# A change to a kernel

A Trainium2 kernel in raw Bass for eight cores. Each change is traced through the code before it is run; then its result is given, and at the end why.

## The inputs

From the reference program:

~~~python
kernel_name = 'mk_seq_postln_d1_jaxref_1024_22cbdc'
def setup_inputs(seed: int = 0):
    np.random.seed(seed)
    _w = jnp.asarray
    def _L0_attn_setup():
        import jax, jax.numpy as jnp
        import numpy as np
        DIM = 1024
        NUM_HEADS = 16
        NUM_GROUPS = 8
        def grouped_linear(x, w, b):
            B, N, Cin = x.shape
            G = w.shape[0]
            xg = x.reshape(B, N, G, Cin // G)
            out = jnp.einsum('bngi,gio->bngo', xg, w)
            out = out.reshape(B, N, -1)
            if b is not None:
                out = out + b
            return out
        key = jax.random.key(seed)
        k1, k2, k3, k4 = jax.random.split(key, 4)
        G = NUM_GROUPS
        x = jax.random.normal(k1, (2, 2048, DIM), dtype=jnp.float32)
        w_qkv = jax.random.normal(k2, (G, DIM // G, 3 * DIM // G), dtype=jnp.float32) * (DIM // G) ** (-0.5)
        w_proj = jax.random.normal(k3, (G, DIM // G, DIM // G), dtype=jnp.float32) * (DIM // G) ** (-0.5)
        b_proj = jax.random.normal(k4, (DIM,), dtype=jnp.float32) * 0.02
        return {'x': x, 'w_qkv': w_qkv, 'w_proj': w_proj, 'b_proj': b_proj}
    _L0_attn_in = _L0_attn_setup()
    def _L0_ffn_setup():
        import jax, jax.numpy as jnp
        import numpy as np
        HIDDEN = 1024
        INNER = 4096
        def _weight_quant(w):
            scale = 1.0 / jnp.clip(jnp.mean(jnp.abs(w)), 1e-05)
            wq = jnp.clip(jnp.round(w * scale), -1.0, 1.0) / scale
            return w + jax.lax.stop_gradient(wq - w)
        def _act_quant(x):
            scale = 127.0 / jnp.clip(jnp.max(jnp.abs(x), axis=-1, keepdims=True), 1e-05)
            xq = jnp.clip(jnp.round(x * scale), -128.0, 127.0) / scale
            return x + jax.lax.stop_gradient(xq - x)
        def _bitlinear(x, w):
            return jnp.einsum('bsi,oi->bso', _act_quant(x), _weight_quant(w))
        key = jax.random.key(seed)
        k0, k1, k2, k3 = jax.random.split(key, 4)
        x = jax.random.normal(k0, (4, 2048, HIDDEN), dtype=jnp.float32)
        w_gate = jax.random.normal(k1, (INNER, HIDDEN), dtype=jnp.float32) / np.sqrt(HIDDEN)
        w_up = jax.random.normal(k2, (INNER, HIDDEN), dtype=jnp.float32) / np.sqrt(HIDDEN)
        w_down = jax.random.normal(k3, (HIDDEN, INNER), dtype=jnp.float32) / np.sqrt(INNER)
        return {'x': x, 'w_gate': w_gate, 'w_up': w_up, 'w_down': w_down}
    _L0_ffn_in = _L0_ffn_setup()
    _d = {
        "L0_attn_x": _L0_attn_in["x"],
        "L0_attn_w_qkv": _L0_attn_in["w_qkv"],
        "L0_attn_w_proj": _L0_attn_in["w_proj"],
        "L0_attn_b_proj": _L0_attn_in["b_proj"],
        "L0_ffn_w_gate": _L0_ffn_in["w_gate"],
        "L0_ffn_w_up": _L0_ffn_in["w_up"],
        "L0_ffn_w_down": _L0_ffn_in["w_down"],
    }
    _x0 = _d["L0_attn_x"]
    _d["L0_attn_x"] = jax.random.normal(jax.random.fold_in(jax.random.key(seed), 1), (8, 2048, 1024), dtype=_x0.dtype)
    del _x0
    return _d
~~~

## The kernel

This version passes the check below. Parts that the changes do not touch are left out, as marked.

~~~python
import contextlib
from collections import deque
import numpy as np
import concourse.bass as bass
import concourse.mybir as mybir
from concourse.bass_utils import run_bass_kernel_spmd
F32 = mybir.dt.float32
BF16 = mybir.dt.bfloat16
# ... lines 9 to 14 stand in the diff
C0 = 16.0
EPS = 1e-5
RND = 1536.0
BASE = 16512
LIMIT = 229344
class Sem:
    def __init__(self, ctx, nc, name):
# ... lines 22 to 24 left out
    def tok(self):
        return (self, self.n)
class Queue:
    def __init__(self, sem, attach):
        self.sem = sem
# ... lines 30 to 34 left out
        for tok in after:
# ... lines 36 to 44 left out
    def do(self, fn, *after, tick=True):
        need = self._needed(after)
        last = None
        if need and self.attach:
            last = need.pop()
        for s, v in need:
            self.ops.append((None, s.handle, v, None))
        if tick:
            self.sem.n += 1
        self.ops.append((fn, last, self.sem.handle if tick else None, 1))
        return (self.sem, self.sem.n) if tick else None
    def dma(self, sem, out, in_, *after, accum=None, transpose=False):
        for s, v in self._needed(after):
            self.ops.append((None, s.handle, v, None))
        sem.n += 16
        if transpose:
            fn = lambda e: e.dma_start_transpose(out, in_)
        elif accum is not None:
            fn = lambda e: e.dma_start(out, in_, accum_op=accum)
        else:
            fn = lambda e: e.dma_start(out, in_)
        self.ops.append((fn, None, sem.handle, 16))
        return (sem, sem.n)
# ... lines 68 to 70 left out
    def replay(self, e):
        for fn, a, b, n in self.ops:
# ... lines 73 to 76 left out
            if a is not None:
                ins.wait_op(a[0].handle, a[1], "sem-ge")
            if b is not None:
                ins.then_inc(b, n)
def build():
    nc = bass.Bass("TRN2", target_bir_lowering=False)
    ctx = contextlib.ExitStack()
    xT_d = nc.dram_tensor("xT", [8, 128, 2048], F32, kind="ExternalInput")
    x_d = nc.dram_tensor("x", [2048, 1024], F32, kind="ExternalInput")
    wqkv_d = nc.dram_tensor("wqkv", [128, 3072], F32, kind="ExternalInput")
    wproj_d = nc.dram_tensor("wproj", [128, 1024], F32, kind="ExternalInput")
    bproj_d = nc.dram_tensor("bproj", [1, 1024], F32, kind="ExternalInput")
    w_d = [nc.dram_tensor(n, [32, 128, 1024], F32, kind="ExternalInput")
           for n in ("wg", "wu", "wd")]
    y_d = nc.dram_tensor("y", [2048, 1024], F32, kind="ExternalOutput")
    k_s = nc.dram_tensor("k_s", [8, 128, 2048], BF16, kind="Internal")
    v_s = nc.dram_tensor("v_s", [8, 128, 3072], BF16, kind="Internal")
    q_s = nc.dram_tensor("q_s", [8, 128, 1024], BF16, kind="Internal")
    rd_s = nc.dram_tensor("rd_s", [32, 1024], F32, kind="Internal")
    at_s = nc.dram_tensor("at_s", [16, 128, 8, 128], BF16, kind="Internal")
    xp_s = nc.dram_tensor("xp_s", [2048, 1024], F32, kind="Internal")
    off = [BASE]
    def alloc(name, shape, dtype, at=None):
        nbytes = mybir.dt.size(dtype)
        for d in shape[1:]:
            nbytes *= d
        nbytes = (nbytes + 31) // 32 * 32
        if at is None:
            at = off[0]
# ... lines 106 to 127 stand in the diff
        xqT.append(t_)
        if i == 0:
            QS, _ = alloc("QS", [128, 2, 1024], BF16, at=o_)
    T_sb = [alloc(f"T{i}", [128, 512], F32)[0] for i in range(2)]
    h_sb, hh_sb, h_o = [], [], []
    for i in range(2):
        t_, o_ = alloc(f"h{i}", [128, 4096], BF16)
        h_sb.append(t_)
        hh_sb.append(alloc(f"hh{i}", [128, 4096], FP16, at=o_)[0])
        h_o.append(o_)
    wqkv_sb, _ = alloc("wqkv_sb", [128, 3072], BF16, at=h_o[0])
    hqT, hqT_o = [], []
    for i in range(2):
        t_, o_ = alloc(f"hqT{i}", [128, 32, 128], BF16)
        hqT.append(t_)
        hqT_o.append(o_)
    Y2, Y2_o = [], []
    for i in range(2):
        t_, o_ = alloc(f"Y2{i}", [128, 1024], F32)
# ... lines 147 to 153 stand in the diff
    wst, _ = alloc("wst", [128, 24], F32)
    lnA, _ = alloc("lnA", [128, 32], F32)
    lnB, _ = alloc("lnB", [128, 32], F32)
    tsc, _ = alloc("tsc", [128, 16], F32)
    csc, _ = alloc("csc", [128, 16], F32)
    sdc, _ = alloc("sdc", [128, 16], F32)
# ... lines 160 to 165 stand in the diff
    def bank(i, n=1, lo=0):
        return ps[:, 512 * i + lo: 512 * (i + n)]
    sems = {}
    def sem(name):
        if name not in sems:
            sems[name] = Sem(ctx, nc, name)
        return sems[name]
    pe = Queue(sem("pe"), False)
    act = Queue(sem("act"), True)
    dve = Queue(sem("dve"), True)
    pool = Queue(sem("pool"), True)
    sp = Queue(sem("sp"), False)
    free = {i: [] for i in range(8)}
    t_ones = pool.do(lambda e: e.memset(ones[:, :], 1.0))
# ... lines 180 to 274 stand in the diff
        while budget[0] > 0 and not wdone[0]:
            nxt = next(wgen, None)
# ... lines 277 to 285 stand in the diff
    qs_free = [None, None]
    def qkv_unit(p, what, j):
        c = {"q": p, "k": 8 + p, "v": 16 + p}[what]
        g, co = c // 3, (c % 3) * 128
        b = 6 + unit[0] % 2
# ... lines 291 to 297 stand in the diff
                    ps[:, 512 * b + 128 * i:512 * b + 128 * (i + 1)],
                    xT_sb[:, g, 512 * j + 128 * i:512 * j + 128 * (i + 1)], wt,
                    start=True, stop=True), *pre, tick=(i == 3))
            dst = V_sb[buf][:, 4 * j:4 * j + 4, :].rearrange(
                "p k (a c) -> p k a c", a=3)[:, :, 0:3:2, :]
            src = bank(b).rearrange("p (k a c) -> p k a c", k=4, a=2)
            t = dve.do(lambda e: e.tensor_copy(dst, src), tp, last_pv.get(p - 2), vst.get(p - 2))
            vt[(p, j)] = t
            if j == 3:
                vst[p] = pool.dma(sem(f"vst{p}"), v_s[p],
                                  V_sb[buf][:, :, :].rearrange("p k c -> p (k c)"), t, t_v1[buf])
        else:
            tp = pe.do(lambda e: e.matmul(bank(b), wt, xT_sb[:, g, 512 * j:512 * j + 512],
                                          start=True, stop=True), *pre)
            if what == "k":
                t = dve.do(lambda e: e.tensor_copy(K_sb[buf][:, 512 * j:512 * j + 512], bank(b)),
                           tp, last_st.get(p - 2), kst.get(p - 2))
                kt[(p, j)] = t
                if j == 3:
                    kst[p] = pool.dma(sem(f"kst{p}"), k_s[p], K_sb[buf][:, :], t)
            elif j < 2:
                t = dve.do(lambda e: e.tensor_copy(Q_sb[buf][:, 512 * j:512 * j + 512], bank(b)),
                           tp, last_st.get(p - 2))
                qt[(p, j)] = t
            else:
                t = dve.do(lambda e: e.tensor_copy(QS[:, buf, 512 * (j - 2):512 * (j - 1)], bank(b)),
                           tp, qs_free[buf])
                if j == 3:
                    qst[p] = pool.dma(sem(f"qst{p}"), q_s[p], QS[:, buf, :], t)
                    qs_free[buf] = qst[p]
        free[b] = [t]
        t_qkv_last[0] = tp
    def qkv_units(p):
        for j in range(4):
            yield p, "k", j
            if j < 2:
                yield p, "q", j
            yield p, "v", j
        yield p, "q", 2
        yield p, "q", 3
    def load_pair(P):
        buf, p = P % 2, P % 8
        t = pool.dma(sem(f"kl{buf}"), K_sb[buf][:, :], k_s[p], kst[p], kst.get(P - 2), last_st[P - 2])
        tq = pool.dma(sem(f"ql{buf}"), Q_sb[buf][:, :], q_s[p], qst[p], last_st[P - 2])
        tv = pool.dma(sem(f"vl{buf}"), V_sb[buf][:, :, :].rearrange("p k c -> p (k c)"), v_s[p],
                      vst[p], vst.get(P - 2), last_pv[P - 2])
        for j in range(4):
            kt[(P, j)] = t
            vt[(P, j)] = tv
        qt[(P, 0)] = qt[(P, 1)] = tq
# ... lines 348 to 360 stand in the diff
        return P, qc, kc
    def emit_st(i):
        P, qc, kc = step_of(i)
        buf = P % 2
        sb = 2 * (i % 2)
        pre = (exp_tok.get(i - 2), kt[(P, kc // 4)], qt[(P, qc)])
        for h in range(2):
            lo = 64 * h
            t = pe.do(lambda e, lo=lo, h=h: e.matmul(
                bank(sb + h), K_sb[buf][lo:lo + 64, 128 * kc:128 * kc + 128],
                Q_sb[buf][lo:lo + 64, 512 * qc:512 * qc + 512],
                start=True, stop=True, tile_position=(lo, 0)), *pre, tick=(h == 1))
# ... lines 373 to 380 stand in the diff
        buf = P % 2
        for h in range(2):
            pre = [exp_tok[i], vt[(P, kc // 4)], t_v1[buf]]
# ... lines 384 to 395 stand in the diff
        last_pv[P] = t
        if kc == 15:
            norm(2 * P + qc, td)
    def norm(u, td):
# ... lines 400 to 406 stand in the diff
        t1 = pool.dma(s, R8[b][64:128, 0:8], U[0:1, 512:1024].rearrange("r (q c) -> r q c", c=8))
        def recip():
            t2 = dve.do(lambda e: e.reciprocal(R8[b][:, 8:16], R8[b][:, 0:8]), t1, r8_tok[b])
# ... lines 410 to 424 stand in the diff
                ao_free[b] = t5
                at_tok[(p, qg)] = t5
            later.append((now[0] + 3, mult))
        later.append((now[0] + 3, recip))
    def run_later(force=False):
        again = True
        while again:
            again = False
            for n, (when, fn) in enumerate(later):
                if force or when <= now[0]:
                    later.pop(n)
                    fn()
# ... lines 437 to 459 stand in the diff
        while bg and left > 0:
            cost, fn = bg.popleft()
            left -= cost
            fn()
        bg_credit[0] = min(0.0, left)
    bg_credit = [0.0]
    xb_free = [[], []]
# ... lines 467 to 473 left out
    def load_tile(t):
        b = t % 2
        s = sem(f"xb{b}")
        t1 = pool.dma(s, XB[b][:, :], x_d[128 * t:128 * t + 128, :], *xb_free[b])
        xb_tok[t] = pool.dma(s, XB[b][:, :], bproj_d[0:1, :].broadcast_to([128, 1024]), t1,
                             accum=ALU.add)
    def load_at(t):
        b = t % 2
        atl_tok[t] = pool.dma(sem(f"atl{b}"), AT[b][:, :, :], at_s[t], at_free[b],
                              *[at_tok[(p, t // 4)] for p in range(8)])
# ... lines 484 to 490 left out
        for _ in range(3):
# ... lines 492 to 495 left out
    def ln_stats(ln, src, tok):
        box = {}
# ... lines 498 to 504 left out
    def proj_half(t, hf):
        b = t % 2
        bk = 6 + hf
        for j in range(4):
            g = 4 * hf + j
            tp = pe.do(lambda e, g=g, j=j: e.matmul(
# ... lines 511 to 514 left out
        td = dve.do(lambda e: e.tensor_tensor(XB[b][:, sl], bank(bk), XB[b][:, sl], ALU.add),
                    tp, xb_tok[t])
        free[bk] = [td]
        if hf == 0:
            ytok[0] = td
            return
        at_free[b] = tp
        y = XB[b]
        s0, s1, box = ln_stats(lnA, y, (ytok[0], td))
        bg.append((0.62, s0))
        bg.append((2.6, s1))
        def x0():
            box["x"] = dve.do(lambda e: e.tensor_scalar(y[:, :], y[:, :], lnA[:, 12:13], lnA[:, 14:15],
                                                        ALU.subtract, ALU.mult), box["t"])
            xp_tok[t] = sp.dma(sem(f"xps{b}"), xp_s[128 * t:128 * t + 128, :], y[:, :], box["x"])
        def x1():
            o = dve.do
            tt = o(lambda e: e.tensor_reduce(lnA[:, 16:17], y[:, :], AX.X, ALU.max,
# ... lines 533 to 541 stand in the diff
            tt = dve.do(lambda e: e.tensor_scalar(XQh[:, :], y[:, :], lnA[:, 19:20], RND,
                                                  ALU.mult, ALU.add), box["s"], xq_free[0])
            xb_free[b] = [tt, xp_tok[t]]
            tt = dve.do(lambda e: e.tensor_scalar(XQ[:, :], XQh[:, :], -RND, None, ALU.add), tt)
            xqT_tok[t] = sp.dma(sem(f"xqT{b}"), xqT[b][:, :, :], XQ[:, :], tt, xqT_free[b],
                                qs_free[0], qs_free[1], transpose=True)
            xq_free[0] = xqT_tok[t]
        bg.append((0.8, x0))
        bg.append((2.2, x1))
        bg.append((1.2, x2))
# ... lines 552 to 558 left out
    def gu_block(t, oc):
        b = t % 2
        gb, ub = pairs[pair_i[0] % len(pairs)]
# ... lines 562 to 564 left out
        T = T_sb[k]
# ... lines 566 to 568 left out
        for w, bk in ((0, gb), (1, ub)):
            for half in range(2):
                for ic in range(4 * half, 4 * half + 4):
                    pre = [xqT_tok[t], t_tern[(w, 8 * q + ic)]]
                    if ic == 0:
                        pre += free[bk]
                    tp = pe.do(lambda e, ic=ic, w=w, bk=bk: e.matmul(
# ... lines 576 to 579 left out
            if w == 0:
                ta = act.do(lambda e: e.activation(T[:, :], bank(gb), AF.Tanh, bias=0.0,
                                                   scale=tsc[:, t:t + 1]), tp, T_free[k], sc_tok[t])
# ... lines 583 to 585 left out
            else:
# ... lines 587 to 591 left out
                bg.append((0.7, lambda: hmax(t, oc, th)))
            yield
        if oc == 7:
            xqT_free[b] = tp
            bg.append((1.0, lambda: hscale(t)))
            for c in range(4):
                bg.append((0.75, lambda c=c: hquant(t, c)))
    h_alias = [[], []]
    hm_tok = {}
    def hmax(t, oc, th):
        hm_tok[t] = dve.do(lambda e: e.tensor_reduce(hm[:, 8 * (t % 2) + oc:8 * (t % 2) + oc + 1],
                                                     h_sb[t % 2][:, 512 * oc:512 * oc + 512],
                                                     AX.X, ALU.max, apply_absolute_value=True), th)
    hs_tok = {}
    def hscale(t):
# ... lines 607 to 616 stand in the diff
        sl = slice(1024 * c, 1024 * c + 1024)
        tt = dve.do(lambda e: e.tensor_scalar(hh_sb[b][:, sl], h_sb[b][:, sl], hm[:, 19:20], RND,
                                              ALU.mult, ALU.add), hs_tok[t])
        tt = dve.do(lambda e: e.tensor_scalar(h_sb[b][:, sl], hh_sb[b][:, sl], -RND, None, ALU.add), tt)
        alias = hqT_alias[b] if t < 2 else []
        tk = sp.dma(sem(f"hqT{b}{c}"), hqT[b][:, 8 * c:8 * c + 8, :], h_sb[b][:, sl], tt,
                    hqT_free[b], *alias, transpose=True)
        hq_tok[(t, c)] = tk
        h_free[b] = tk
        if c == 3:
            h_alias[b] = [hq_tok[(t, j)] for j in range(4)]
    hqT_alias = [[], []]
    y2_tok = {}
    y2_free = [[], []]
    y_tok = []
    def load_xp(t):
        b = t % 2
        y2_tok[t] = sp.dma(sem(f"y2l{b}"), Y2[b][:, :], xp_s[128 * t:128 * t + 128, :],
                           xp_tok[t], *y2_free[b])
    def down(t):
        b = t % 2
        pr = pairs[pair_i[0] % len(pairs)]
# ... lines 639 to 644 stand in the diff
            for jc in range(32):
                pre = [hq_tok[(t, jc // 8)], t_tern[(2, jc)]]
                if jc == 0:
                    pre += free[bk]
                tp = pe.do(lambda e, jc=jc, bk=bk, sl=sl: e.matmul(
                    bank(bk), hqT[b][:, jc, :], W_sb[2][:, jc, sl],
                    start=(jc == 0), stop=(jc == 31)), *pre, tick=(jc == 31))
                if jc % 4 == 3:
# ... lines 653 to 659 stand in the diff
        hqT_free[b] = tp
        s0, s1, box = ln_stats(lnB, Y, tds)
        def fin():
            tt = dve.do(lambda e: e.tensor_scalar(Y[:, :], Y[:, :], lnB[:, 12:13], lnB[:, 14:15],
                                                  ALU.subtract, ALU.mult), box["t"])
            tk = sp.dma(sem(f"yst{b}"), y_d[128 * t:128 * t + 128, :], Y[:, :], tt)
            y2_free[b] = [tk]
            y_tok.append(tk)
# ... lines 668 to 710 stand in the diff
        bgstep(1.0)
    seq = [("P", 1), ("GU", 0), ("P", 2), ("GU", 1), ("X", 0), ("D", 0)]
    for t in range(2, 7):
        seq += [("P", t + 1), ("GU", t), ("X", t - 1), ("D", t - 1)]
    seq += [("GU", 7), ("X", 6), ("D", 6), ("P", 8), ("X", 7), ("D", 7), ("P", 9), ("GU", 8)]
    for t in range(9, 15):
        seq += [("P", t + 1), ("GU", t), ("X", t - 1), ("D", t - 1)]
    seq += [("GU", 15), ("X", 14), ("D", 14), ("X", 15), ("D", 15)]
    n_q = 7 * 2 + 8 * 32 + 6 * 16
    rate = (NSTEP - ast[0]) / (n_q - 4.0)
# ... lines 721 to 745 stand in the diff
                    bgstep(1.0)
                pairs = [(6, 7), (0, 1), (2, 3), (4, 5)]
                load_at(8)
            proj_half(t, 0)
            tick(0.3)
            proj_half(t, 1)
            tick(0.3)
            if t + 1 < 16:
                load_tile(t + 1)
                if t + 1 != 8:
                    load_at(t + 1)
# ... lines 757 to 772 stand in the diff
                y2_free[t] = [stage_tok[t]]
            load_xp(t)
        else:
            while (t, 3) not in hq_tok:
                bgstep(1.0)
            for _ in down(t):
                tick(1.1)
    while bg:
        bgstep(1.0)
    sp.wait(*y_tok)
    with nc.Block() as block:
        @block.sync
        def _(e):
            sp.replay(e)
        @block.scalar
        def _(e):
            act.replay(e)
        @block.vector
        def _(e):
            dve.replay(e)
        @block.tensor
        def _(e):
            pe.replay(e)
        @block.gpsimd
        def _(e):
# ... lines 798 to 800 left out
def kernel(L0_attn_x, L0_attn_w_qkv, L0_attn_w_proj, L0_attn_b_proj,
# ... lines 802 to 805 left out
    xT = [np.ascontiguousarray(x[c].T).reshape(8, 128, 2048) for c in range(8)]
    wqkv = np.ascontiguousarray(f32(L0_attn_w_qkv).transpose(1, 0, 2)).reshape(128, 3072)
# ... lines 808 to 821 left out
~~~

## The check

Each version is built for the chip and then run in the instruction-level simulator with its race detector on. The run must end, and the outputs must be finite and agree with the reference within bounds. A version can fail by a data race, a semaphore race, a deadlock, NaN or inf, wrong values, a read of memory that it has not written, or a refusal by the build. The simulator fills memory that was never written with NaN and refuses most reads of bytes that still belong to an earlier tile. The race detector takes semaphore waits and drains, with what follows from them, as order. Queue order serves between TensorE's matmuls and transposes, except in the row-tile case below; on another engine it does not order a compute instruction's write after an earlier compute instruction's read, whatever the distance. It also counts as data races, when nothing orders them, two engines on one PSUM bank and 32-partition quadrant, reads included; two matmuls from different row tiles of one tiling mode into one bank and quadrant; and two Pool instructions in which different Q7 cores both read or both write the same 16 partitions, the cores being counted from each operand's start partition. A wait on an engine's compute instruction covers its earlier compute instructions. Most reads of SBUF or PSUM bytes last written under another tensor's name are refused, padding included.

## Change 1, to the kernel above

~~~diff
--- before.py
+++ after.py
@@ -9,6 +9,7 @@
 FP16 = mybir.dt.float16
 FP8 = mybir.dt.float8e4
 I32 = mybir.dt.int32
+I8 = mybir.dt.int8
 AF = mybir.ActivationFunctionType
 ALU = mybir.AluOpType
 AX = mybir.AxisListType
@@ -106,22 +107,27 @@
             off[0] = at + nbytes
         assert at + nbytes <= LIMIT, f"SBUF overflow: {name} {at + nbytes}"
         return nc.alloc_sbuf_tensor_at(name, list(shape), dtype, offset=at), at
-    W_sb = []
+    W_sb, W_o = [], []
     for n in ("wgq", "wuq", "wdq"):
         t_, wo = alloc(n, [128, 32, 1024], FP8)
         W_sb.append(t_)
+        W_o.append(wo)
     xT_sb, _ = alloc("xT_sb", [128, 8, 2048], BF16, at=wo)
     K_sb = [alloc(f"K{i}", [128, 2048], BF16)[0] for i in range(2)]
     V_sb = [alloc(f"V{i}", [128, 16, 192], BF16)[0] for i in range(2)]
     Q_sb = [alloc(f"Q{i}", [128, 1024], BF16)[0] for i in range(2)]
-    P_sb = [alloc(f"P{i}", [128, 1024], BF16)[0] for i in range(3)]
+    P_sb = [alloc(f"P{i}", [128, 1024], BF16)[0] for i in range(4)]
     AO = [alloc(f"AO{i}", [128, 512], BF16)[0] for i in range(2)]
     AT = [alloc(f"AT{i}", [128, 8, 128], BF16)[0] for i in range(2)]
     wproj_sb, _ = alloc("wproj_sb", [128, 1024], BF16)
-    XB = [alloc(f"XB{i}", [128, 1024], F32)[0] for i in range(2)]
+    XB, XB_o = [], []
+    for i in range(2):
+        t_, o_ = alloc(f"XB{i}", [128, 1024], F32)
+        XB.append(t_)
+        XB_o.append(o_)
     XQ, XQo = alloc("XQ", [128, 1024], BF16)
     XQh, _ = alloc("XQh", [128, 1024], FP16, at=XQo)
-    G1, _ = alloc("G1", [128, 1024], BF16)
+    G1 = [alloc(f"G1{i}", [128, 1024], I8)[0] for i in range(2)]
     xqT = []
     for i in range(2):
         t_, o_ = alloc(f"xqT{i}", [128, 8, 128], BF16)
@@ -147,7 +153,8 @@
         Y2.append(t_)
         Y2_o.append(o_)
     U_sb = [alloc(f"U{i}", [128, 1024], F32)[0] for i in range(2)]
-    RB = [alloc(f"RB{i}", [128, 512], F32)[0] for i in range(2)]
+    U_sb += [alloc(f"U{2 + i}", [128, 1024], F32, at=XB_o[i])[0] for i in range(2)]
+    RB = [alloc("RB", [128, 512], F32)[0]] * 2
     R8 = [alloc(f"R8{i}", [128, 16], F32)[0] for i in range(2)]
     ones, _ = alloc("ones", [128, 128], F32)
     asum, _ = alloc("asum", [128, 96], F32)
@@ -160,6 +167,7 @@
     hm, _ = alloc("hm", [128, 32], F32)
     stage_o = [Y2_o[0], Y2_o[1], hqT_o[1], hqT_o[1] + 4096,
                h_o[1], h_o[1] + 4096, hqT_o[0], hqT_o[0] + 4096]
+    stage_o += [W_o[1] + 4096 * i for i in range(8)]
     stage = [alloc(f"stage{i}", [128, 1024], F32, at=o)[0]
              for i, o in enumerate(stage_o)]
     ps = ctx.enter_context(nc.psum_tensor("ps", [128, 4096], F32))
@@ -180,95 +188,137 @@
     t_v1 = []
     for i in range(2):
         t_v1.append(pool.do(lambda e, i=i: e.memset(V_sb[i][:, :, 64:128], 1.0)))
-    t_wqkv = pool.dma(sem("wqkv"), wqkv_sb[:, :], wqkv_d[:, :])
-    t_xT = {}
-    for g in (0, 2, 5, 3, 6, 1, 4, 7):
-        t_xT[g] = pool.dma(sem(f"xT{g}"), xT_sb[:, g, :], xT_d[g])
+    stage_tok = [None] * 16
+    t_w, t_xT = {}, {}
+    def wcols(g, n=1):
+        return slice(384 * g, 384 * (g + n))
+    for n, (g, s_, lo) in enumerate(((2, 6, 0), (0, 6, 384), (5, 7, 0))):
+        t_w[g] = sp.dma(sem(f"w0{n}"), stage[s_][:, lo:lo + 384], wqkv_d[:, wcols(g)])
+    first = ((2, 0), (0, 0), (5, 0), (2, 1), (0, 1), (5, 1))
+    for n, (g, hf) in enumerate(first):
+        t_xT[(g, hf)] = sp.dma(sem(f"x0{n}"), stage[n][:, :], xT_d[g][:, 1024 * hf:1024 * hf + 1024])
+    for g, s_, lo in ((2, 6, 0), (0, 6, 384), (5, 7, 0)):
+        t_w[g] = act.do(lambda e, g=g, s_=s_, lo=lo: e.copy(
+            wqkv_sb[:, wcols(g)], stage[s_][:, lo:lo + 384]), t_w[g])
+        stage_tok[s_] = t_w[g]
+    t_first = t_xT[(5, 1)]
+    for n, (g, hf) in enumerate(first):
+        dst = xT_sb[:, g, 1024 * hf:1024 * hf + 1024]
+        if n in (0, 3, 4):
+            t_xT[(g, hf)] = act.do(lambda e, n=n, dst=dst: e.copy(dst, stage[n][:, :]), t_xT[(g, hf)])
+        else:
+            t_xT[(g, hf)] = dve.do(lambda e, n=n, dst=dst: e.tensor_copy(dst, stage[n][:, :]),
+                                   t_xT[(g, hf)])
+        stage_tok[n] = t_xT[(g, hf)]
+    for g, n in ((3, 2), (6, 2), (1, 1)):
+        t = pool.dma(sem(f"w1{g}"), wqkv_sb[:, wcols(g, n)], wqkv_d[:, wcols(g, n)], t_first)
+        for k in range(n):
+            t_w[g + k] = t
+    for g in (3, 6, 1, 4, 7):
+        t_xT[(g, 0)] = t_xT[(g, 1)] = pool.dma(sem(f"xT{g}"), xT_sb[:, g, :], xT_d[g])
     t_wproj = pool.dma(sem("wproj"), wproj_sb[:, :], wproj_d[:, :])
-    order = []
-    for w in (0, 1):
-        order += [("sum", w, k) for k in range(32)]
-    for q in range(4):
+    order = [("sum", 1, k, k % 8, True) for k in range(32)]
+    order += [("red", 1)]
+    order += [("sum", 0, k, k % 8, True) for k in range(16, 32)]
+    order += [("sum", 0, k, k, True) for k in range(16)]
+    order += [("red", 0), ("fin", 1), ("fin", 0)]
+    order += [("tern", 0, k, k, False) for k in range(16)]
+    order += [("tern", 1, k, k % 8, True) for k in range(16)]
+    for q in (2, 3):
         for w in (0, 1):
-            order += [("tern", w, 8 * q + j) for j in range(8)]
-    order += [("sum", 2, k) for k in range(32)]
-    order += [("tern", 2, k) for k in range(32)]
-    NFULL = 128
-    slot_of = [n % 8 if n < NFULL else (n - NFULL) % 4 for n in range(len(order))]
-    stage_tok = [None] * 8
+            order += [("tern", w, 8 * q + j, j, True) for j in range(8)]
+    order += [("sum", 2, k, k % 4, True) for k in range(32)]
+    order += [("red", 2), ("fin", 2)]
+    order += [("tern", 2, k, k % 4, True) for k in range(32)]
+    loads = [o for o in order if len(o) == 5 and o[4]]
     load_tok = {}
-    loads_out = [0]
-    t_tern = {}
-    t_stat = {}
-    g1_tok = [None]
+    n_load = [0]
+    t_tern, t_stat = {}, {}
+    t_red = {}
+    g1_tok = [None, None]
+    g1_n = [0]
     unit = [0]
     t_qkv_last = [None]
-    def load_more(upto):
-        while loads_out[0] < min(upto, len(order)):
-            n = loads_out[0]
-            kind, w, k = order[n]
-            s = slot_of[n]
-            load_tok[n] = sp.dma(sem(f"stg{s}"), stage[s][:, :], w_d[w][k],
-                                 stage_tok[s])
-            loads_out[0] += 1
-    def stats(w):
-        t = dve.do(lambda e: e.tensor_reduce(wst[:, 8 * w:8 * w + 1], asum[:, 32 * w:32 * w + 32],
-                                             AX.X, ALU.add), dve.sem.tok())
-        b = 6 + unit[0] % 2
-        unit[0] += 1
-        tp = pe.do(lambda e: e.matmul(ps[:, 512 * b:512 * b + 1], ones[:, :], wst[:, 8 * w:8 * w + 1],
-                                      start=True, stop=True), t, t_ones, *free[b])
-        t = dve.do(lambda e: e.tensor_scalar(wst[:, 8 * w + 1:8 * w + 2], ps[:, 512 * b:512 * b + 1],
-                                             1.0 / 4194304.0, 1e-5, ALU.mult, ALU.max), tp)
-        free[b] = [t]
-        dve.do(lambda e: e.tensor_scalar(wst[:, 8 * w + 2:8 * w + 3], wst[:, 8 * w + 1:8 * w + 2],
-                                         0.5, None, ALU.mult), t)
-        t = dve.do(lambda e: e.tensor_scalar(wst[:, 8 * w + 3:8 * w + 4], wst[:, 8 * w + 1:8 * w + 2],
-                                             -0.5, None, ALU.mult), t)
+    slot_user = [None] * 16
+    done_users = set()
+    def load_more():
+        while n_load[0] < len(loads):
+            o = loads[n_load[0]]
+            kind, w, k, s_, _ = o
+            if slot_user[s_] is not None and slot_user[s_] not in done_users:
+                return
+            load_tok[o] = sp.dma(sem(f"stg{s_}"), stage[s_][:, :], w_d[w][k], stage_tok[s_])
+            slot_user[s_] = ("tern", 0, k, s_, False) if kind == "sum" and w == 0 and k < 16 else o
+            n_load[0] += 1
+    def used(o, t):
+        stage_tok[o[3]] = t
+        done_users.add(o)
+        load_more()
+    def reduce_w(w):
+        t_red[w] = dve.do(lambda e: e.tensor_reduce(
+            wst[:, 8 * w:8 * w + 1], asum[:, 32 * w:32 * w + 32], AX.X, ALU.add), dve.sem.tok())
+        box = {}
+        def total():
+            b = 6 + unit[0] % 2
+            unit[0] += 1
+            t_red[w] = pe.do(lambda e: e.matmul(
+                ps[:, 512 * b:512 * b + 1], ones[:, :], wst[:, 8 * w:8 * w + 1],
+                start=True, stop=True), t_red[w], t_ones, *free[b])
+            t = dve.do(lambda e: e.tensor_scalar(wst[:, 8 * w + 1:8 * w + 2], ps[:, 512 * b:512 * b + 1],
+                                                 1.0 / 4194304.0, 1e-5, ALU.mult, ALU.max), t_red[w])
+            free[b] = [t]
+            t_stat[w] = dve.do(lambda e: e.reciprocal(wst[:, 8 * w + 2:8 * w + 3],
+                                                      wst[:, 8 * w + 1:8 * w + 2]), t)
+        later.append((now[0] + 4, total))
+    def final_w(w):
+        if w not in t_stat:
+            return False
+        t = t_stat[w]
         if w == 0:
-            t = dve.do(lambda e: e.tensor_scalar(wst[:, 4:5], wst[:, 1:2], 0.5 / 127.0, None, ALU.mult), t)
-        if w == 1:
-            t = dve.do(lambda e: e.tensor_scalar(wst[:, 12:13], wst[:, 9:10], wst[:, 1:2],
-                                                 0.5 / 16129.0, ALU.mult, ALU.mult), t)
+            dve.do(lambda e: e.tensor_scalar(wst[:, 4:5], wst[:, 1:2], 0.5 / 127.0, None, ALU.mult), t)
+            t_stat["c"] = dve.do(lambda e: e.tensor_scalar(
+                wst[:, 12:13], wst[:, 9:10], wst[:, 1:2], 0.5 / 16129.0, ALU.mult, ALU.mult), t_stat[1])
         if w == 2:
-            t = dve.do(lambda e: e.tensor_scalar(wst[:, 20:21], wst[:, 17:18], 1.0 / 127.0, None, ALU.mult), t)
-        t_stat[w] = t
+            t_stat["d"] = dve.do(lambda e: e.tensor_scalar(
+                wst[:, 20:21], wst[:, 17:18], 1.0 / 127.0, None, ALU.mult), t)
+        return True
     def weight_ops():
-        for n, (kind, w, k) in enumerate(order):
-            s = slot_of[n]
-            def a(n=n, w=w, k=k, s=s, kind=kind):
-                if kind == "sum":
-                    stage_tok[s] = dve.do(
-                        lambda e: e.tensor_reduce(asum[:, 32 * w + k:32 * w + k + 1], stage[s][:, :],
-                                                  AX.X, ALU.add, apply_absolute_value=True),
-                        load_tok[n])
-                    load_more(n + 9 if n + 9 <= NFULL else max(NFULL, n + 5))
+        for o in order:
+            if o[0] == "red":
+                reduce_w(o[1])
+                yield 0.2, None
+                continue
+            if o[0] == "fin":
+                while not final_w(o[1]):
+                    yield None, None
+                yield 0.4, None
+                continue
+            kind, w, k, s_, loaded = o
+            src = stage[s_]
+            if kind == "sum":
+                t = dve.do(lambda e, w=w, k=k, src=src: e.tensor_reduce(
+                    asum[:, 32 * w + k:32 * w + k + 1], src[:, :], AX.X, ALU.add,
+                    apply_absolute_value=True), load_tok[o])
+                if not (w == 0 and k < 16):
+                    used(o, t)
                 else:
-                    if w not in t_stat:
-                        stats(w)
-                    g1_tok[0] = dve.do(
-                        lambda e: e.tensor_scalar(G1[:, :], stage[s][:, :], wst[:, 8 * w + 3:8 * w + 4],
-                                                  None, ALU.is_lt),
-                        g1_tok[0], t_stat[w], load_tok[n])
-            def b(n=n, w=w, k=k, s=s):
-                if w == 2:
-                    dst = W_sb[2][:, k, :]
-                else:
-                    dst = W_sb[w][:, k, :]
-                extra = t_qkv_last[0] if w == 2 else None
-                t = dve.do(
-                    lambda e: e.scalar_tensor_tensor(dst, stage[s][:, :], wst[:, 8 * w + 2:8 * w + 3],
-                                                     G1[:, :], ALU.is_gt, ALU.subtract, saturate=False),
-                    g1_tok[0], extra)
-                g1_tok[0] = t
-                stage_tok[s] = t
-                t_tern[(w, k)] = t
-                load_more(n + 9 if n + 9 <= NFULL else max(NFULL, n + 5))
-            if kind == "sum":
-                yield 1.25, a
-            else:
-                yield 0.78, a
-                yield 1.15, b
+                    stage_tok[s_] = t
+                yield 1.25, None
+                continue
+            b = g1_n[0] % 2
+            g1_n[0] += 1
+            t = dve.do(lambda e, w=w, src=src, b=b: e.tensor_scalar(
+                G1[b][:, :], src[:, :], wst[:, 8 * w + 2:8 * w + 3], 1.0, ALU.mult, ALU.min),
+                g1_tok[b], t_stat[w], load_tok.get(o))
+            used(o, t)
+            yield 0.8, None
+            extra = t_qkv_last[0] if w == 2 else None
+            g1_tok[b] = dve.do(lambda e, w=w, k=k, b=b: e.tensor_scalar(
+                W_sb[w][:, k, :], G1[b][:, :], -1.0, None, ALU.max, saturate=False), t, extra)
+            t_tern[(w, k)] = g1_tok[b]
+            yield 0.75, None
+    later = []
+    now = [0]
     wgen = weight_ops()
     wdone = [False]
     def weight_step(budget):
@@ -277,9 +327,10 @@
             if nxt is None:
                 wdone[0] = True
                 return
+            if nxt[0] is None:
+                return
             budget[0] -= nxt[0]
-            nxt[1]()
-    load_more(8)
+    load_more()
     kt, vt, qt = {}, {}, {}
     last_st, last_pv = {}, {}
     kst, vst, qst = {}, {}, {}
@@ -291,7 +342,7 @@
         unit[0] += 1
         buf = p % 2
         wt = wqkv_sb[:, g * 384 + co:g * 384 + co + 128]
-        pre = [t_wqkv, t_xT[g], *free[b]]
+        pre = [t_w[g], t_xT[(g, j // 2)], *free[b]]
         if what == "v":
             for i in range(4):
                 tp = pe.do(lambda e, i=i: e.matmul(
@@ -348,13 +399,11 @@
     NSTEP = 512
     exp_tok, st_tok, pv_tok = {}, {}, {}
     at_tok = {}
-    u_free = [[], []]
+    u_free = [[], [], [], []]
     ao_free = [None, None]
     r8_tok = [None, None]
     rb_free = [None, None]
     pv_free = [None, None]
-    later = []
-    now = [0]
     def step_of(i):
         P, r = divmod(i, 32)
         qc, kc = divmod(r, 16)
@@ -373,8 +422,8 @@
         st_tok[i] = t
         last_st[P] = t
         exp_tok[i] = act.do(lambda e: e.activation(
-            P_sb[i % 3][:, :], bank(sb, 2), AF.Exp, bias=-C0, scale=0.125),
-            pv_tok.get(i - 3), t)
+            P_sb[i % 4][:, :], bank(sb, 2), AF.Exp, bias=-C0, scale=0.125),
+            pv_tok.get(i - 4), t)
         free[sb] = free[sb + 1] = [exp_tok[i]]
     def emit_pv(i):
         P, qc, kc = step_of(i)
@@ -384,12 +433,13 @@
             if kc == 0:
                 pre.append(pv_free[h])
             t = pe.do(lambda e, h=h: e.matmul(
-                bank(4 + h), V_sb[buf][:, kc, 64 * h:64 * h + 128], P_sb[i % 3][:, 512 * h:512 * h + 512],
+                bank(4 + h), V_sb[buf][:, kc, 64 * h:64 * h + 128], P_sb[i % 4][:, 512 * h:512 * h + 512],
                 start=(kc == 0), stop=(kc == 15)), *pre, tick=(h == 1 or kc == 15))
             if kc == 15:
                 u = 2 * P + qc
-                td = dve.do(lambda e, h=h: e.tensor_copy(U_sb[u % 2][:, 512 * h:512 * h + 512], bank(4 + h)),
-                            t, *u_free[u % 2])
+                ub = u % 4 if u < 14 else u % 2
+                td = dve.do(lambda e, h=h: e.tensor_copy(U_sb[ub][:, 512 * h:512 * h + 512], bank(4 + h)),
+                            t, *u_free[ub])
                 pv_free[h] = td
                 free[4 + h] = [td]
         pv_tok[i] = t
@@ -400,7 +450,8 @@
         P, qc = divmod(u, 2)
         b = u % 2
         p, qg = P % 8, 2 * (P // 8) + qc
-        U = U_sb[b]
+        ub = u % 4 if u < 14 else u % 2
+        U = U_sb[ub]
         s = sem(f"den{b}")
         pool.dma(s, R8[b][0:64, 0:8], U[64:65, 0:512].rearrange("r (q c) -> r q c", c=8),
                  td, r8_tok[b])
@@ -410,15 +461,16 @@
             t3 = pool.dma(sem(f"rds{b}"), rd_s[u].rearrange("(q c) -> q c", c=8), R8[b][:, 8:16], t2)
             r8_tok[b] = t3
             sr = sem(f"rb{b}")
-            pool.dma(sr, RB[b][0:64, :], rd_s[u:u + 1, 0:512].broadcast_to([64, 512]), t3, rb_free[b])
+            pool.dma(sr, RB[b][0:64, :], rd_s[u:u + 1, 0:512].broadcast_to([64, 512]), t3, rb_free[0])
             t4 = pool.dma(sr, RB[b][64:128, :], rd_s[u:u + 1, 512:1024].broadcast_to([64, 512]))
             def mult():
                 ta = pool.do(lambda e: e.tensor_tensor(
-                    AO[b][0:64, :], U[0:64, 0:512], RB[b][0:64, :], ALU.mult), ao_free[b], t4)
+                    AO[b][0:64, :], U[0:64, 0:512], RB[b][0:64, :], ALU.mult), ao_free[b],
+                    pool.sem.tok(), t4)
                 tb = pool.do(lambda e: e.tensor_tensor(
                     AO[b][64:128, :], U[64:128, 512:1024], RB[b][64:128, :], ALU.mult))
-                rb_free[b] = tb
-                u_free[b] = [tb, t1]
+                rb_free[0] = tb
+                u_free[ub] = [tb, t1]
                 t5 = pool.dma(sem(f"at{P}_{qc}"),
                               at_s[4 * qg:4 * qg + 4, :, p, :].rearrange("t r q -> r t q"),
                               AO[b][:, :].rearrange("r (t q) -> r t q", t=4), tb, ta)
@@ -437,23 +489,25 @@
                     again = True
                     break
     ast = [0]
-    def att_step():
+    def att_steps(n):
         i = ast[0]
         if i >= NSTEP:
-            return False
-        now[0] += 1
-        P, qc, kc = step_of(i)
+            return
+        n = min(n, NSTEP - i)
         if i == 0:
             emit_st(0)
             emit_st(1)
-        if i + 2 < NSTEP:
-            emit_st(i + 2)
-        emit_pv(i)
-        ast[0] += 1
-        run_later()
-        if qc == 0 and kc == 4 and 8 <= P + 1 < 16:
-            load_pair(P + 1)
-        return True
+        for k in range(n):
+            if i + 2 + k < NSTEP:
+                emit_st(i + 2 + k)
+        for k in range(n):
+            now[0] += 1
+            emit_pv(i + k)
+            ast[0] += 1
+            run_later()
+            P, qc, kc = step_of(i + k)
+            if qc == 0 and kc == 4 and 8 <= P + 1 < 16:
+                load_pair(P + 1)
     bg = deque()
     def bgstep(us):
         left = us + bg_credit[0]
@@ -533,9 +587,9 @@
                                              apply_absolute_value=True), box["x"])
             tt = o(lambda e: e.tensor_scalar(lnA[:, 17:18], lnA[:, 16:17], 1e-5, None, ALU.max), tt)
             o(lambda e: e.tensor_scalar(tsc[:, t:t + 1], lnA[:, 17:18], wst[:, 4:5], None, ALU.mult),
-              tt, t_stat[0])
+              tt, t_stat["c"])
             sc_tok[t] = o(lambda e: e.tensor_scalar(csc[:, t:t + 1], lnA[:, 17:18], lnA[:, 17:18],
-                                                    wst[:, 12:13], ALU.mult, ALU.mult), t_stat[1])
+                                                    wst[:, 12:13], ALU.mult, ALU.mult), t_stat["c"])
             tt = o(lambda e: e.reciprocal(lnA[:, 18:19], lnA[:, 17:18]), tt)
             box["s"] = o(lambda e: e.tensor_scalar(lnA[:, 19:20], lnA[:, 18:19], 127.0, None, ALU.mult), tt)
         def x2():
@@ -607,10 +661,8 @@
         o = dve.do
         c = 8 * (t % 2)
         tt = o(lambda e: e.tensor_reduce(hm[:, 16:17], hm[:, c:c + 8], AX.X, ALU.max), hm_tok[t])
-        tt = o(lambda e: e.tensor_scalar(hm[:, 17:18], hm[:, 16:17], 1e-5, None, ALU.max), tt)
-        o(lambda e: e.tensor_scalar(sdc[:, t:t + 1], hm[:, 17:18], wst[:, 20:21], None, ALU.mult),
-          tt, t_stat[2])
-        tt = o(lambda e: e.reciprocal(hm[:, 18:19], hm[:, 17:18]), tt)
+        tt = o(lambda e: e.tensor_scalar(sdc[:, t:t + 1], hm[:, 16:17], 1e-5, None, ALU.max), tt)
+        tt = o(lambda e: e.reciprocal(hm[:, 18:19], sdc[:, t:t + 1]), tt)
         hs_tok[t] = o(lambda e: e.tensor_scalar(hm[:, 19:20], hm[:, 18:19], 127.0, None, ALU.mult), tt)
     def hquant(t, c):
         b = t % 2
@@ -639,6 +691,8 @@
         pair_i[0] += 1
         tds = []
         Y = Y2[b]
+        t_sd = dve.do(lambda e: e.tensor_scalar(sdc[:, t:t + 1], sdc[:, t:t + 1], wst[:, 20:21], None,
+                                                ALU.mult), hs_tok[t], t_stat["d"])
         for hf in range(2):
             bk = pr[hf]
             sl = slice(512 * hf, 512 * hf + 512)
@@ -653,7 +707,7 @@
                     if jc == 31:
                         td = dve.do(lambda e, bk=bk, sl=sl: e.scalar_tensor_tensor(
                             Y[:, sl], bank(bk), sdc[:, t:t + 1], Y[:, sl], ALU.mult, ALU.add),
-                            hs_tok[t], y2_tok[t], tp)
+                            t_sd, y2_tok[t], tp)
                         free[bk] = [td]
                         tds.append(td)
                     yield
@@ -668,43 +722,39 @@
         bg.append((0.62, s0))
         bg.append((2.6, s1))
         bg.append((0.8, fin))
-    b0 = [12.0]
-    weight_step(b0)
-    units = deque(qkv_units(0))
-    for n in range(14):
-        if units:
-            qkv_unit(*units.popleft())
-        b0[0] = 0.6
-        weight_step(b0)
-    credit = [0.0]
-    units = deque()
+    for u_ in (("k", 0), ("q", 0), ("v", 0), ("k", 1), ("v", 1)):
+        qkv_unit(0, *u_)
+    credit = [2.6]
+    units = deque([(0, "k", 2), (0, "v", 2), (0, "k", 3), (0, "v", 3), (0, "q", 1),
+                   (0, "q", 2), (0, "q", 3)])
     for i in range(256):
         P = i // 32
-        if i % 32 == 0 and P + 1 < 8:
-            units = deque(qkv_units(P + 1))
-        att_step()
-        if units and i % 2 == 1:
+        if i % 32 == 8 and P + 1 < 8:
+            units.extend(qkv_units(P + 1))
+        att_steps(1)
+        if units and (i < 8 or i % 2 == 1):
             qkv_unit(*units.popleft())
-        credit[0] += 0.75
+        credit[0] = min(credit[0] + 0.62, 3.0)
         if credit[0] > 0:
             weight_step(credit)
-        if i == 250:
-            load_tile(0)
+    assert not units
     def att(n):
         for _ in range(n):
-            att_step()
-            credit[0] += 0.9
-            if credit[0] > 0 and not wdone[0]:
+            att_steps(1)
+            credit[0] = min(credit[0] + 0.8, 3.0)
+            if credit[0] > 0:
                 weight_step(credit)
+    xb_free[0], xb_free[1] = list(u_free[2]), list(u_free[3])
+    load_tile(0)
+    load_tile(1)
+    att(16)
+    load_at(0)
+    load_at(1)
     att(10)
-    load_at(0)
-    load_tile(1)
-    load_at(1)
-    att(4)
     proj_half(0, 0)
     att(1)
     proj_half(0, 1)
-    for _ in range(10):
+    for _ in range(9):
         att(1)
         bgstep(1.0)
     while bg:
@@ -721,25 +771,28 @@
     acc = [0.0]
     def tick(bgus):
         acc[0] += rate
-        while acc[0] >= 1.0 and ast[0] < NSTEP:
-            acc[0] -= 1.0
-            att_step()
+        if acc[0] >= 2.0 and ast[0] < NSTEP:
+            acc[0] -= 2.0
+            att_steps(2)
         if ast[0] >= NSTEP:
             now[0] += 1
             run_later()
         if not wdone[0]:
-            credit[0] = min(credit[0], 0.0) + 0.75
+            credit[0] = min(credit[0] + 0.9, 2.0)
             if credit[0] > 0:
                 weight_step(credit)
         bgstep(bgus)
-    while (1, 31) not in t_tern:
-        credit[0] = 1.0
-        weight_step(credit)
+    def need_weights(w, k):
+        while (w, k) not in t_tern:
+            credit[0] = 1.0
+            weight_step(credit)
+            if credit[0] == 1.0:
+                run_later(force=True)
     for kind, t in seq:
         if kind == "P":
             if t == 8:
                 while ast[0] < NSTEP:
-                    att_step()
+                    att_steps(1)
                 while later:
                     run_later(force=True)
                 while bg:
@@ -757,16 +810,15 @@
         elif kind == "GU":
             if t == 0:
                 h_alias[0] = [t_qkv_last[0]]
-                hqT_alias[0] = [stage_tok[6], stage_tok[7]]
-            if t == 1:
-                h_alias[1] = [stage_tok[4], stage_tok[5]]
             for oc in range(8):
+                need_weights(1, 8 * (oc // 2) + 7)
+                if t == 0 and oc == 7:
+                    hqT_alias[0] = [stage_tok[6], stage_tok[7]]
+                    h_alias[1] = [stage_tok[4], stage_tok[5]]
                 for _ in gu_block(t, oc):
                     tick(0.62)
         elif kind == "X":
-            while not wdone[0]:
-                credit[0] = 1.0
-                weight_step(credit)
+            need_weights(2, 31)
             if t == 0:
                 hqT_alias[1] = [stage_tok[2], stage_tok[3]]
             if t < 2:
~~~

### Trace

1. Hunks in order.
   - `I8` is added.
   - `W_o` keeps the W offsets.
   - `P_sb` goes from three to four tiles.
   - `XB_o` is kept, and `G1` becomes two int8 tiles.
   - `U2`, `U3` lie over XB0, XB1, and `RB` becomes one tile.
   - Eight stages (8-15) lie over `W_sb[1]`.
   - The first x and wqkv parts are loaded through stages, with per-group `t_w` and half `t_xT`.
   - The weight order, loads, statistics and ternary are rewritten; `later`/`now` move up.
   - QKV waits change, exp waits `pv_tok.get(i - 4)`, and U goes by `ub`.
   - The RB waits change, and `att_steps(n)` replaces the single step.
   - `tsc`, `csc`, `sdc` change, and `t_sd` is added.
   - The start, `tick`, `need_weights` and the aliases change.

2. Space. P adds 2048 B and RB drops 2048 B. G1 stays at 2048 B in all. The U2/U3 and stage overlays add nothing. The total is unchanged, so `LIMIT` holds.

3. First loads. Groups 2, 0, 5 go through stages 6, 7; `wcols(3,2)`, `(6,2)`, `(1,1)` give 3, 4, 6, 7, 1. All eight are present, and pair 0 needs exactly g = 0 (q), 2 (k), 5 (v). `t_xT[(g, j // 2)]` fits halves of 1024 columns. `stage_tok[6]` ends as the ACT token of group 0, issued after group 2, so a later load into stage 6 follows both reads. The Pool DMAs cast, which that queue allows; SP only copies fp32.

4. Can a weight op find no load? Slots run k%8 through sum 1 and sum 0 (16-31), then k for 0-15. Slot 0's user at sum 0 k=0 is recorded as `("tern", 0, k, s_, False)`, exactly the tuple in `order`, so tern 1 k=0 is loaded once tern 0 k=0 calls `used`. Tern 1 k=8 follows tern 1 k=0; q=2 j=0 follows tern 1 k=8; sum 2 follows q=3. Each load precedes its reader, and every wait is on a token issued earlier, so no cycle over semaphores arises.

5. Stages 8-15 over `W_sb[1]`. Tern 1 k writes 1024 B at k·1024, inside stage 8+k//4, which tern 0 read earlier on DVE. Queue order would not do for that. The second op waits `t`, the first op of the same tern, and a wait on it covers the earlier DVE reads. All 32 rows are written under the W name before PE reads them behind `t_tern`.

6. Ternary values. Column 2 is now the reciprocal of the mean. `mult`, `min` 1.0, a store to int8, then `max` -1.0 gives clip(round(w/mean)), provided the store rounds to nearest. The Trainium skill does not say how the store rounds; truncation would move the threshold from 0.5 to 1. The extreme is near -7, so no overflow. G1[b] is rewritten behind `g1_tok[b]`, and the second op waits the first. `wst` scalars are fp32 [P,1] pointers, legal on VectorE.

7. `total()` for w=2 uses bank 6 or 7 while gate/up groups live in (6, 7). Could it land inside an open group, where `start=True` clears bits over the bank? Units: 5 + 7 + 7·12 = 96 plus two totals = 98, so bank 6, the gate bank. Timing must be counted.
   - Cost before red 2: sums 80, reds 0.4, fins 0.8, terns 64·1.55 = 99.2, sum 2 40; total 220.4.
   - Credit before `seq`: 2.6 + 256·0.62, less 0.22 at the first cap, plus 36·0.8 = 189.9. The fin 0 stall (about steps 127-129) peaks near 2.2, below the cap.
   - 189.9 + 0.9m > 220.4 gives m = 34, the last tick of GU 0 (P 1 has 2, GU 0 has 32 by `n_q`).
   - Rate is 220/362 = 0.6077. Ten pairs are done for m = 33 to 36, so `now` is base+20, and `total` needs base+24. Twelve pairs come at m = 40.
   - Ticks 35-36 are P 2; 37-40 are the four yields of GU 1 oc 0.

8. Tick 40 is therefore the tick after the fourth yield, when both groups of that block are closed. The lines that set `free[gb]` there are left out (583 to 585). `total` waits `*free[b]`, sets `free[b] = [t]`, and the next block takes `pre += free[bk]`. An error of a tick in red's place would not move it. Totals 1 and 0 fall in the QKV phase, where each unit is emitted whole. This place closes, though only by arithmetic.

9. QKV supply. Units of pair P+1 are added at i%32 = 8 and taken at odd i 9 to 31, twelve of them. `emit_st` of the next pair starts at i%32 = 30, with eleven done, K and Q included. For pair 0, st 8 at i=6 needs k2 (taken i=0), st 16 at i=14 needs q1 (i=4), pv 8 needs v2 (i=1). The queue empties before i = 232, so `assert not units` holds.

10. `att_steps(2)` emits st i+2 and i+3, then pv i and i+1. The exp of i+3 writes P[(i+3)%4] and waits pv i-1, already emitted; its banks wait exp i+1. The tiles of i..i+3 are distinct.

11. U over XB. u = 10, 11 are the last in U2, U3; 12 to 15 use 0, 1. `xb_free` takes `u_free[2]`, `u_free[3]` after i=255; mult of u=11 ran near step 198. `[tb, t1]` covers both Pool reads and both den DMAs. XB is then written by DMA before any read under its name.

12. One RB. Recip waits `rb_free[0]`, the latest `tb`, which covers `ta`; the second RB DMA sits behind that wait on the Pool queue. Units are 16 steps apart, recip and mult are done within 6, so two never interleave. `ta` waits `t4`, the full count of both DMAs.

13. Scales. `"c"` waits only `t_stat[1]`, but reads column 1 of w=0; the DVE op before it waits `t_stat[0]`, and the in-order queue holds `"c"` behind it. `t_sd` waits `hs_tok[t]`, which covers the reciprocal's read of `sdc`, and `t_stat["d"]`, set since `need_weights(2, 31)` precedes.

14. Aliases. `hqT_alias[0]` and `h_alias[1]` are set at GU 0 oc 7, after `need_weights(1, 31)`, when slots 4-7 have had their last user; hquant(0) is queued afterwards. At X 0, 27 µs of the ternary is done, so the loop finishes the rest and slots 0-3 are final before `hqT_alias[1]` and `y2_free`.

15. Weighing. No fault was found that the printed lines show. The riskiest new access is the bank 6 matmul of `total` for w=2; it lands at tick 40, between blocks, and `*free[b]` closes it. Remaining doubt lies in the int8 rounding and in `saturate=False` on `tensor_scalar`. The forecast is a pass.

Verdict before the run: it passes the check (chance of passing: 80 in 100).

### Result

The version passed the check. It also gave the right result on a Trainium2 chip.

## Why change 1 passed

A near version failed with a data race:

~~~text
RaceCondition: Single-core race (core 0)
WRITE(P1_54) without proper synchronization with prior op READ(P1_54) which is PE instruction #1395, but this WRITE is only synchronized with PE instructions through #1394.
Prior Instruction I-5439 :  PE Matmult out=[dt.float32@ps_set+2048:[[4096, 128], [1, 512]]] in=[dt.bfloat16@P1_54_set:[[1024, 128], [1, 512]], dt.bfloat16@V1_50_set+768:[[3072, 128], [1, 128]]] start_tensor_calc=False stop_tensor_calc=False tile_size=(128, 128) tile_position=(0, 0) 
[cut]
~~~

From that version to this one (the hunks that bear on the fault; 3 others are left out):

~~~diff
--- before.py
+++ after.py
@@ -117,5 +117,5 @@
     V_sb = [alloc(f"V{i}", [128, 16, 192], BF16)[0] for i in range(2)]
     Q_sb = [alloc(f"Q{i}", [128, 1024], BF16)[0] for i in range(2)]
-    P_sb = [alloc(f"P{i}", [128, 1024], BF16)[0] for i in range(3)]
+    P_sb = [alloc(f"P{i}", [128, 1024], BF16)[0] for i in range(4)]
     AO = [alloc(f"AO{i}", [128, 512], BF16)[0] for i in range(2)]
     AT = [alloc(f"AT{i}", [128, 8, 128], BF16)[0] for i in range(2)]
@@ -423,6 +423,6 @@
         last_st[P] = t
         exp_tok[i] = act.do(lambda e: e.activation(
-            P_sb[i % 3][:, :], bank(sb, 2), AF.Exp, bias=-C0, scale=0.125),
-            pv_tok.get(i - 3), t)
+            P_sb[i % 4][:, :], bank(sb, 2), AF.Exp, bias=-C0, scale=0.125),
+            pv_tok.get(i - 4), t)
         free[sb] = free[sb + 1] = [exp_tok[i]]
     def emit_pv(i):
@@ -434,5 +434,5 @@
                 pre.append(pv_free[h])
             t = pe.do(lambda e, h=h: e.matmul(
-                bank(4 + h), V_sb[buf][:, kc, 64 * h:64 * h + 128], P_sb[i % 3][:, 512 * h:512 * h + 512],
+                bank(4 + h), V_sb[buf][:, kc, 64 * h:64 * h + 128], P_sb[i % 4][:, 512 * h:512 * h + 512],
                 start=(kc == 0), stop=(kc == 15)), *pre, tick=(h == 1 or kc == 15))
             if kc == 15:
~~~

The easiest place to break is the new two-step order. `tick` calls `att_steps(2)`, which emits the scores and exps of i+2 and i+3 before the value matmuls of i and i+1. The exp of i+3 must therefore not write a P tile that step i still reads. With `P_sb[i % 4]` it writes the tile of step i-1 and waits `pv_tok.get(i - 4)`, which is the token of i-1, already emitted.

The near version shows what this prevents. With three tiles, the exp of i+3 writes the tile of step i, and its `pv_tok.get(i - 3)` asks for the token of i. That matmul is not yet emitted, so the lookup returns None and no wait is made.

The message fits the first pair exactly. 256 + 16 + 10 + 1 + 9 = 292 steps precede `seq`. Step 292 has P = 9, kc = 4, and 292 % 3 = 1. The printed read takes `P1`, `V1` at 768 = 4·192, and writes bank 4, h = 0. The unsynchronized write names only P1; it is likely the exp of 295, and 295 % 3 = 1. That a write needs a wait against an earlier read on another engine comes from the check; the missing token comes from the code.

The trace in hindsight. The forecast was right. Step 10 decided it: it runs the pair order and finds pv i-1 "already emitted", the very order whose absence made the near version race. Step 15 ranked the bank 6 matmul of `total` as riskiest instead; the P ring was the place a near version broke. The counts of step 7 hold (220.4, 189.9, m = 34, tick 40), but its pair (6, 7) for that block and the `free[gb]` lines of step 8 are left out. The pass settles step 6's open doubt on the int8 store and step 15's on `saturate=False` as far as this check and the chip run compare values.

To carry over. When a loop is regrouped so that several producers are emitted before their consumers, check that each buffer's reuse token already exists when it is looked up. A `.get` on a later token silently drops the wait; here a fourth tile makes the token one already emitted.
